# A change to a kernel

A Trainium2 kernel in raw Bass. Each change is traced through the code before it is run; then its result is given, and at the end why.

## The inputs

From the reference program:

~~~python
kernel_name = 'mk_xattn_ffn_d1_seqx_r8_4f8848'
~~~

The reference program's inputs, by name, type and shape:

~~~text
x: float32 [4, 256, 256]
ctx_1024: float32 [4, 256, 128]
L0_xattn_in_proj_w: float32 [256, 128]
L0_xattn_conv_w: float32 [256, 4]
L0_xattn_conv_b: float32 [256]
L0_xattn_x_proj_w: float32 [40, 256]
L0_xattn_dt_proj_w: float32 [256, 8]
L0_xattn_dt_proj_b: float32 [256]
L0_xattn_A_log: float32 [256, 16]
L0_xattn_D: float32 [256]
L0_ffn_sw1: float32 [2, 256, 176]
L0_ffn_sb1: float32 [2, 176]
L0_ffn_sw2: float32 [2, 176, 256]
L0_ffn_sb2: float32 [2, 256]
L0_ffn_rw1: float32 [32, 256, 176]
L0_ffn_rb1: float32 [32, 176]
L0_ffn_rw2: float32 [32, 176, 256]
L0_ffn_rb2: float32 [32, 256]
L0_ffn_router_w: float32 [256, 32]
L0_ffn_router_b: float32 [32]
~~~

## The kernel

This version passes the check below. Parts that the changes do not touch are left out, as marked.

~~~python
from contextlib import ExitStack
import concourse.bass as bass
from concourse import mybir
F32 = mybir.dt.float32
F32R = mybir.dt.float32r
BF16 = mybir.dt.bfloat16
ALU = mybir.AluOpType
ACT = mybir.ActivationFunctionType
AX = mybir.AxisListType
P = 128
B, L, DX = 4, 256, 256
DC_IN = 128
KD = DX // P
NS, DR, KC = 16, 8, 4
NR, NSH, HID, TOPK = 32, 2, 176, 6
NT_S = -(-NSH * HID // P)
NT_R = NR * HID // P
NT = NT_S + NT_R
PAIRS = [[0, 1], [2]] + [[t, t + 1] for t in range(NT_S, NT, 2)]
# ... lines 20 to 25 stand in the diff
LOWEST = -3.0e38
HUGE = 3.0e38
WCH = 4
NW = -(-NT // WCH)
PAR = {}
_at = 0
for _name, _n in (("win", DX), ("cw", KD * KC), ("cb", KD), ("xall", KD * NXA), ("dtw", DX), ("dtb", KD),
                  ("alog", KD * NS), ("dd", KD), ("rw", KD * NR), ("rb", NR), ("b1", NT), ("ident", P)):
    PAR[_name] = (_at, _at + _n)
# ... lines 35 to 44 stand in the diff
    for _k in range(KD):
        _u = 2 * _c + _k
        UNITS += [(("decay", _c, _k), max(_u - 1, 0)), (("bu", _c, _k), _u), (("scan", _c, _k), _u),
# ... lines 48 to 58 stand in the diff
    HEAD += [(("decay", _c, _k), 0) for _k in range(KD)] + [(("bu", _c, _k), 0) for _k in range(KD)]
    HEAD += [(n, 0) for n in ((), ("stats",), ("rs1", "nb1"), ("zz",), ("ez1",), ("ez2",), ("ez3",), ("zmul",))[_c]]
    HEAD += [(("scan", _c, _k), 0) for _k in range(KD)]
    HEAD += [(("C", _c), 0)] + [(("prod", _c, _k), 0) for _k in range(KD)] + [(("piece", _c), 0)]
# ... lines 63 to 74 stand in the diff
            return ctx.enter_context(nc.sbuf_tensor(name, shape, dt))
        def ps(name, shape, dt=F32):
# ... lines 77 to 84 stand in the diff
        w1l = sb("w1l", [P, NT, KD * P], F32R)
# ... lines 86 to 92 stand in the diff
        win, cb, dtb, dd, rb, b1, ident = (pv(n) for n in ("win", "cb", "dtb", "dd", "rb", "b1", "ident"))
        xall = pv("xall").rearrange("p (k m) -> p k m", k=KD)
        cw = pv("cw").rearrange("p (k m) -> p k m", k=KD)
# ... lines 96 to 102 stand in the diff
        st6 = sb("st6", [P, KD, 6])
        mv = sb("mv", [P, KD, 2])
        rs1 = sb("rs1", [P, KD])
        nb1 = sb("nb1", [P, KD])
        cv = sb("cv", [P, KD, L])
        e1 = sb("e1", [P, KD, L])
# ... lines 109 to 113 left out
        sz = sb("sz", [P, KD, L])
# ... lines 115 to 118 left out
        x1 = sb("x1", [P, 2, KD, L])
# ... lines 120 to 124 left out
        xh = sb("xh", [P, 2, KD, L], F32R)
        xl = sb("xl", [P, 2, KD, L], F32R)
        lg = sb("lg", [P, 2, NR + 2])
        m8 = sb("m8", [P, 2, 8])
        nm = sb("nm", [P, 2])
        sink = sb("sink", [P, 1])
        rep = sb("rep", [P, 2, NR + 2])
        ex = sb("ex", [P, 2, NR])
        mask = sb("mask", [P, 2, NR])
        em = sb("em", [P, 2, NR])
# ... lines 135 to 160 stand in the diff
                                                                                        "dve_router_step"))
        act_front_step, act_z_step = sem("act_front_step"), sem("act_z_step")
        aexp_done, aneg_done, const_done = sem("aexp_done"), sem("aneg_done"), sem("const_done")
# ... lines 164 to 172 stand in the diff
        def wait_w2(eng, b, p):
            eng.wait_ge(ld_w2[p % RING], b * (16 * NP // RING) + 16 * (p // RING + 1))
        class Steps:
            def __init__(self, eng, s, per):
                self.eng, self.s, self.n, self.per, self.base = eng, s, per, per, 0
            def start(self, b):
                assert self.n == self.per, self.n
                self.n, self.base = 0, b * self.per
            def did(self, ins):
                ins.then_inc(self.s, 1)
                self.n += 1
            def wait(self):
                self.eng.wait_ge(self.s, self.base + self.n)
            def then(self, ins):
                self.did(ins)
                self.wait()
        def run(eng, pair, step):
            def beside(b, p, this=True, later=True):
                return ([(n, b + 1) for n, at in THIS if this and at == p] +
                        [(n, b + 2) for n, at in NEXT if later and at == p])
            for name, b in HEAD:
                step(name, b)
            for p in range(SKEW):
                pair(0, p, OPEN[p])
            with eng.Fori(0, B - 2) as i:
                for p in range(SKEW, NP):
# ... lines 199 to 205 left out
            for p in range(SKEW, NP):
                pair(B - 1, p, [])
        def before(b, p, d):
            return (b, p - d) if p >= d else (b - 1, p - d + NP)
        def exists(b, p, d):
            return not (type(b) is int and b == 0 and p < d)
        def split(b, p):
            return p in SPLIT or (type(b) is int and b == B - 1)
        def nth_split(b, p):
            return b * len(SPLIT) + sum(split(b, q) for q in range(p + 1))
        def first(b):
            return type(b) is int and b == 0
        def products(b, c):
            return (pr, ya)[c % 2] if first(b) else (pr if c else ya)
        @block.sync
        def _(eng):
            eng.dma_start(par[:, 0:NPAR_EARLY], par_d[:, 0:NPAR_EARLY]).then_inc(ld_early, 16)
            eng.dma_start(ctxT[:, 0], ctx_d[:, 0]).then_inc(ld_early, 16)
            eng.dma_start(xr[:, 0], xr_d[:, 0]).then_inc(ld_xr, 16)
            eng.dma_start(par[:, NPAR_EARLY:], par_d[:, NPAR_EARLY:]).then_inc(ld_par, 16)
            eng.dma_start(small[:], small_d).then_inc(ld_par, 16)
            eng.dma_start(selbc[:], selbc_d).then_inc(ld_sel, 16)
            for b in range(2):
                eng.dma_start(x1[:, b], xT_d[:, :, b, :]).then_inc(ld_xT, 16)
            for i in range(NW):
                a, e = i * WCH, min(NT, (i + 1) * WCH)
# ... lines 232 to 267 stand in the diff
            return bb if type(b) is int and b < 2 else misc
        @block.tensor
        def _(pe):
            def sum_states(c):
                for k in range(KD):
                    for j in range(2):
                        if j == 0:
                            pe.wait_ge(S["prod_done"], c * KD + k + 1)
                        mm = pe.matmul(acc[:, k, :], ident, (pr, ya)[c % 2][:, k, j * L:(j + 1) * L],
                                       start=c + k + j == 0, stop=c == NC - 1 and j == 1, skip_group_check=True)
                mm.then_inc(S["y_added"], 1)
            def step(name, b):
                if name[0] == "B":
# ... lines 281 to 283 left out
                    else:
                        if first(b):
                            pe.wait_ge(ld_sel, 16)
                        pe.wait_ge(S["bcs_done"], b + 1)
                        pe.wait_ge(S["sp_done"], b + 1)
                    for j in range(2):
                        mm = pe.matmul(bb[:, j, :], selbc[:, 2 * c + j:2 * c + j + 1].broadcast_to([96, P]), bcs[:],
                                       start=True, stop=True)
                    mm.then_inc(S["b_ready"], 1)
                elif name[0] == "C":
# ... lines 294 to 296 left out
                    for j in range(2):
                        n = NS + 2 * c + j
                        mm = pe.matmul(cc[:, j, :], selbc[:, n:n + 1].broadcast_to([96, P]), bcs[:],
                                       start=True, stop=True)
                    mm.then_inc(S["c_ready"], 1)
                elif name[0] == "sum":
                    sum_states(name[1])
                elif name == "xin":
# ... lines 305 to 314 stand in the diff
                        pe.wait_ge(ld_par, 32)
                    pe.wait_ge(S["u_done"], b + 1)
                    for k in range(KD):
                        mm = pe.matmul(cc[0:NXA, 0, :], xall[:, k, :], u[:, k, :], start=k == 0, stop=k == KD - 1)
                    mm.then_inc(S["xall_done"], 1)
                elif name == "dt":
                    pe.wait_ge(S["dtl_done"], b + 1)
                    for k in range(KD):
                        mm = pe.matmul(bb[:, k, :], dtw[:, k * P:(k + 1) * P], dtl, start=True, stop=True)
# ... lines 324 to 330 stand in the diff
                    mm.then_inc(S["mean_done"], 1)
                elif name == "var":
                    pe.wait_ge(S["sq_done"], b + 1)
# ... lines 334 to 339 stand in the diff
                        for k in range(KD):
# ... lines 341 to 353 stand in the diff
                    pe.wait_ge(S["w2l_done"], nth_split(b, p))
                else:
                    pe.wait_ge(S["hg_done"], b * NP + p + 1)
                    wait_w2(pe, b, p)
                if p == 0:
                    pe.wait_ge(S["ot_done"], b + 1)
                for i, t in enumerate(PAIRS[p]):
                    for k in range(KD):
                        one = slice(k * P, (k + 1) * P)
# ... lines 363 to 369 stand in the diff
                                           skip_group_check=True)
                mm.then_inc(S["l2_done"], 1)
                if p == B2_AT:
                    for k in range(KD):
                        pe.matmul(acc[:, k, :], b2x[:, k * P:(k + 1) * P], gT[:], start=False, stop=False,
                                  skip_group_check=True)
# ... lines 376 to 402 stand in the diff
                if exists(b, p, SKEW):
                    second_layer(*before(b, p, SKEW))
                for name, at in beside:
                    if name in BEHIND:
                        step(name, at)
            run(pe, pair, step)
            for p in range(NP - SKEW, NP):
                second_layer(B - 1, p)
        @block.scalar
        def _(act):
            fr, zs = Steps(act, act_front_step, 3), Steps(act, act_z_step, 3)
            act.preload_act_table_set("natural_log_exp_and_others")
            todo = list(range(NW))
            def split_w1(n):
                for i in todo[:n]:
                    a, e = i * WCH, min(NT, (i + 1) * WCH)
                    act.wait_ge(ld_w1[i % 2], 16 * (i // 2 + 1))
                    act.activation(w1h[:, a:e, :].rearrange("p t m -> p (t m)"), stage[:, i % 2, 0:(e - a) * KD * P],
                                   ACT.Copy).then_inc(w1h_done, 1)
                del todo[:n]
            def step(name, b):
                if name == "cv0":
                    fr.start(b)
                    if first(b):
# ... lines 427 to 429 left out
                    act.wait_ge(S["xin_done"], b + 1)
                    for k in range(KD):
                        ins = act.activation(cv[:, k, :], xin(b)[:, k, :], ACT.Identity, scale=cw[:, k, KC - 1:KC],
                                             bias=cb[:, k:k + 1])
                    ins.then_inc(S["cv0_done"], 1)
                elif name == "econv":
                    act.wait_ge(S["conv_done"], b + 1)
                    act.activation(e1[:], cv[:], ACT.Exp, scale=-1.0).then_inc(S["econv_done"], 1)
                elif name == "usig":
                    if first(b):
                        act.wait_ge(ld_par, 32)
                        act.activation(aneg[:], pv("alog"), ACT.Exp).then_inc(aexp_done, 1)
                    act.wait_ge(S["uclip_done"], b + 1)
                    fr.then(act.activation(e1[:], e1[:], ACT.Ln))
                    act.activation(e1[:], e1[:], ACT.Exp, scale=-1.0).then_inc(S["usig_done"], 1)
                    if first(b):
                        split_w1(1)
                elif name == "dtl":
                    act.wait_ge(S["xall_done"], b + 1)
                    act.activation(dtl, cc[NBC:NXA, 0, :], ACT.Copy).then_inc(S["dtl_done"], 1)
                    if first(b):
                        split_w1(1)
                elif name == "sp":
                    act.wait_ge(S["dt_done"], b + 1)
                    for k in range(KD):
                        ins = act.activation(sp[:, k, :], bb[:, k, :], ACT.Abs, bias=dtb[:, k:k + 1])
                    fr.then(ins)
                    fr.did(act.activation(sp[:], sp[:], ACT.Exp, scale=-1.0))
                    for k in range(KD):
                        act.activation(v[:, k, :], bb[:, k, :], ACT.Relu, bias=dtb[:, k:k + 1])
                    fr.wait()
                    act.activation(sp[:], sp[:], ACT.Ln, bias=1.0).then_inc(S["sp_done"], 1)
                elif name[0] == "decay":
# ... lines 463 to 465 left out
                    else:
                        act.wait_ge(S["delta_done"], b + 1)
                        if first(b):
                            act.wait_ge(aneg_done, 1)
                    for j in range(2):
                        n = k * NS + 2 * c + j
                        ins = act.activation(dA[:, k, j * L + 1:(j + 1) * L], delta[:, k, 1:L], ACT.Exp,
                                             scale=aneg[:, n:n + 1])
                    ins.then_inc(S["da_ready"], 1)
# ... lines 475 to 478 left out
                elif name == "rs1":
                    zs.start(b)
                    act.wait_ge(S["aggr_done"], b + 1)
                    zs.then(act.activation(rs1[:], mv[:, :, 1], ACT.Ln, bias=epsc[:]))
                    act.activation(rs1[:], rs1[:], ACT.Exp, scale=-0.5).then_inc(S["rs1_done"], 1)
# ... lines 484 to 490 stand in the diff
                    act.wait_ge(S["zz_done"], b + 1)
                    act.wait_ge(S["u_done"], b + 1)
                    zs.did(act.activation(ez[:], sz[:], ACT.Exp, scale=-1.0))
                elif name == "ez2":
                    zs.wait()
                    zs.did(act.activation(ez[:], ez[:], ACT.Ln, bias=1.0))
                elif name == "ez3":
                    zs.wait()
                    act.activation(ez[:], ez[:], ACT.Exp, scale=-1.0).then_inc(S["ez_done"], 1)
                elif name == "r2":
                    act.wait_ge(S["var_done"], b + 1)
                    act.activation(r2, misc[:, 0, :], ACT.Ln, bias=epsc[:]).then_inc(S["lnvar_done"], 1)
                    act.wait_ge(S["lnvar_done"], b + 1)
                    act.activation(r2, r2, ACT.Exp, scale=-0.5).then_inc(S["r2_done"], 1)
# ... lines 505 to 510 stand in the diff
                        ins = act.activation(ex[:, t, :], lg[:, t, 0:NR], ACT.Exp, bias=nm[:, t:t + 1])
                    ins.then_inc(S["ex_done"], 1)
            def pair(b, p, beside):
                if first(b) and p < SKEW:
# ... lines 515 to 521 stand in the diff
                if split(b, p):
# ... lines 523 to 544 stand in the diff
            dve.memset(lg[:], LOWEST).then_inc(S["ot_done"], 1)
            dve.memset(g34[:], 1.0 / NSH).then_inc(S["stored"], 16)
            def step(name, b):
                if name == "taps":
                    fr.start(b)
                    if first(b):
                        dve.wait_ge(ld_early, 32)
                    dve.wait_ge(S["xin_done"], b + 1)
                    dve.wait_ge(S["cv0_done"], b + 1)
                    for s in range(1, KC):
                        if s > 1:
                            fr.wait()
                        for k in range(KD):
                            ins = dve.scalar_tensor_tensor(cv[:, k, s:], xin(b)[:, k, 0:L - s],
                                                           cw[:, k, KC - 1 - s:KC - s], cv[:, k, s:],
                                                           ALU.mult, ALU.add)
                            if s < KC - 1:
                                fr.did(ins)
                    ins.then_inc(S["conv_done"], 1)
                elif name == "uclip":
                    dve.wait_ge(S["econv_done"], b + 1)
                    dve.tensor_scalar(e1[:], e1[:], BIG, 1.0, ALU.min, ALU.add).then_inc(S["uclip_done"], 1)
# ... lines 567 to 573 stand in the diff
                    dve.tensor_tensor(u[:], cv[:], e1[:], ALU.mult).then_inc(S["u_done"], 1)
                elif name == "split":
                    dve.wait_ge(S["xall_done"], b + 1)
                    fr.then(dve.tensor_copy(bcs[:], cc[0:96, 0, :]))
                    fr.then(dve.tensor_tensor(bcr, cc[0:96, 0, :], bcs[:], ALU.subtract))
                    fr.then(dve.tensor_copy(bcm, bcr))
                    dve.tensor_copy(bcs[32:64, :], bcm[32:64, :])
                    dve.tensor_tensor(bcs[64:96, :], bcr[64:96, :], bcm[64:96, :],
                                      ALU.subtract).then_inc(S["bcs_done"], 1)
                elif name == "delta":
                    dve.wait_ge(S["sp_done"], b + 1)
                    fr.then(dve.tensor_tensor(delta[:], v[:], sp[:], ALU.add))
                    dve.tensor_tensor(du[:], delta[:], u[:], ALU.mult).then_inc(S["delta_done"], 1)
                elif name[0] == "bu":
# ... lines 588 to 593 left out
                    dve.tensor_tensor(bu[:, k, :].rearrange("p (j l) -> p j l", j=2), bb[:],
                                      du[:, k:k + 1, :].broadcast_to([P, 2, L]), ALU.mult).then_inc(S["bu_done"], 1)
                elif name[0] == "scan":
# ... lines 597 to 600 left out
                    dve.tensor_tensor_scan(bu[:, k, :], dA[:, k, :], bu[:, k, :], 0.0, ALU.mult,
                                           ALU.add).then_inc(S["scan_done"], 1)
                elif name[0] == "prod":
                    c, k = name[1:]
                    dve.wait_ge(S["c_ready"], b * NC + c + 1)
                    if c > 1:
                        if first(b):
                            dve.wait_ge(S["y_added"], c - 1)
                        else:
                            dve.wait_ge(S["y_folded"], ((b - 1) * NC + c - 2) * KD + k + 1)
                    dve.wait_ge(S["scan_done"], (b * NC + c) * KD + k + 1)
                    dve.tensor_tensor(products(b, c)[:, k, :], bu[:, k, :], cc[:].rearrange("p a b -> p (a b)"),
# ... lines 613 to 621 stand in the diff
                        ins = dve.bn_aggr(mv[:, k, :], st6[:, k, :])
                    ins.then_inc(S["aggr_done"], 1)
                elif name == "nb1":
                    dve.wait_ge(S["rs1_done"], b + 1)
                    dve.scalar_tensor_tensor(nb1[:], mv[:, :, 0], -1.0, rs1[:], ALU.mult,
                                             ALU.mult).then_inc(S["nb1_done"], 1)
                elif name == "zmul":
                    dve.wait_ge(S["ez_done"], b + 1)
                    dve.tensor_tensor(sz[:], sz[:], ez[:], ALU.mult).then_inc(S["zmul_done"], 1)
                elif name == "x1":
                    bk.start(b)
                    if first(b):
                        dve.wait_ge(S["y_added"], NC)
                    else:
                        dve.wait_ge(S["y_folded"], b * NC * KD)
                    dve.wait_ge(ld_xT, b * 16 + 16)
                    ysum = acc if first(b) else y
                    for k in range(KD):
                        bk.did(dve.scalar_tensor_tensor(y[:, k, :], u[:, k, :], dd[:, k:k + 1], ysum[:, k, :], ALU.mult,
                                                        ALU.add))
                    bk.wait()
                    dve.wait_ge(S["zmul_done"], b + 1)
                    bk.then(dve.tensor_tensor(y, y, sz[:], ALU.mult))
                    dve.tensor_tensor(x1[:, b % 2], y, x1[:, b % 2], ALU.add).then_inc(S["x1_done"], 1)
                elif name == "centre":
                    dve.wait_ge(S["mean_done"], b + 1)
                    bk.then(dve.tensor_tensor(xc, x1[:, b % 2], misc[:, 0:1, :].broadcast_to([P, KD, L]), ALU.subtract))
                    dve.tensor_tensor(sq, xc, xc, ALU.mult).then_inc(S["sq_done"], 1)
                elif name == "norm":
# ... lines 651 to 653 left out
                    bk.then(dve.tensor_scalar(n1, n2, -0.5, 1.5, ALU.mult, ALU.add))
                    bk.then(dve.tensor_tensor(n2, n1, r2, ALU.mult))
                    dve.tensor_tensor(xs, xc, n2.rearrange("p (o l) -> p o l", o=1).broadcast_to([P, KD, L]),
                                      ALU.mult).then_inc(S["xs_done"], 1)
                elif name == "xl":
                    dve.wait_ge(S["xh_done"], b + 1)
                    dve.tensor_tensor(xl[:, b % 2], xs, xh[:, b % 2].bitcast(F32), ALU.subtract).then_inc(S["xl_done"], 1)
                elif name == "top":
                    own.start(b)
                    dve.wait_ge(S["logits_done"], b + 1)
                    own.then(dve.tensor_tensor(lg[:, :, 0:NR], misc[:, :, 0:NR],
                                              rb.rearrange("p (o n) -> p o n", o=1).broadcast_to([P, 2, NR]), ALU.add))
                    dve.memset(sink[:], 0.0)
                    for t in range(2):
                        own.did(dve.max(m8[:, t, :], lg[:, t, 0:NR]))
                    own.wait()
                    dve.tensor_scalar(nm[:], m8[:, :, 0], -1.0, None, ALU.mult).then_inc(S["nm_done"], 1)
                elif name == "gates":
                    own.then(dve.memset(m8[:, :, TOPK:8], LOWEST))
                    dve.memset(sink[:], 0.0)
                    for t in range(2):
                        own.did(dve.match_replace(rep[:, t, :], m8[:, t, :], lg[:, t, :], HUGE))
                    own.wait()
                    own.then(dve.tensor_tensor(mask[:], rep[:, :, 0:NR], lg[:, :, 0:NR], ALU.not_equal))
                    dve.wait_ge(S["ex_done"], b + 1)
                    own.then(dve.tensor_tensor(em[:], ex[:], mask[:], ALU.mult))
# ... lines 680 to 697 stand in the diff
                if exists(b, p, 1) and split(*before(b, p, 1)):
                    lower_h(*before(b, p, 1))
                if p == SKEW - 1 and exists(b, p, SKEW):
                    final(*before(b, p, SKEW)[:1])
                for name, at in beside:
                    step(name, at)
# ... lines 704 to 715 stand in the diff
        def _(pool):
            todo = list(range(NW))
            def split_w1(n):
                for i in todo[:n]:
                    a, e = i * WCH, min(NT, (i + 1) * WCH)
                    pool.wait_ge(w1h_done, i + 1)
                    pool.tensor_tensor(w1l[:, a:e, :].rearrange("p t m -> p (t m)"),
                                       stage[:, i % 2, 0:(e - a) * KD * P],
                                       w1h[:, a:e, :].rearrange("p t m -> p (t m)").bitcast(F32),
                                       ALU.subtract).then_inc(w1l_done, 1)
# ... lines 726 to 746 left out
            def pair(b, p, beside):
                for name, at in beside:
                    step(name, at)
                if split(b, p):
                    n = len(PAIRS[p])
                    pool.wait_ge(S["w2h_done"], nth_split(b, p))
                    pool.tensor_tensor(w2l[:, p % 4, 0:n, :], w2[:, p % RING, 0:n, :],
                                       w2h[:, p % 4, 0:n, :].bitcast(F32), ALU.subtract).then_inc(S["w2l_done"], 1)
            run(pool, pair, step)
def kernel(**inputs):
    import ml_dtypes
    import numpy as np
    import concourse.bacc as bacc
    from concourse.bass_utils import run_bass_kernel_spmd
    def get(n):
        return np.asarray(inputs[n])
    def halves(a):
        return a.reshape((KD, P) + a.shape[1:]).swapaxes(0, 1)
    x = get("x")
    xa = {k: get("L0_xattn_" + k) for k in ("in_proj_w", "conv_w", "conv_b", "x_proj_w", "dt_proj_w", "dt_proj_b",
                                            "A_log", "D")}
    ff = {k: get("L0_ffn_" + k) for k in ("sw1", "sb1", "sw2", "sb2", "rw1", "rb1", "rw2", "rb2", "router_w",
                                          "router_b")}
    f32 = x.dtype
# ... lines 771 to 783 stand in the diff
    par = np.zeros((P, NPAR), f32)
    def put(name, a):
        par[:, PAR[name][0]:PAR[name][1]] = a.reshape(P, -1)
    put("win", xa["in_proj_w"].T)
    put("xall", np.concatenate([xp[:, :, DR:]] * 3 + [xp[:, :, :DR]], axis=2))
# ... lines 789 to 793 left out
    put("dd", halves(xa["D"]))
    put("rw", halves(ff["router_w"]))
    put("rb", np.broadcast_to(ff["router_b"], (P, NR)))
    put("b1", b1.reshape(NT, P).T)
    put("ident", np.eye(P, dtype=f32))
# ... lines 799 to 806 stand in the diff
        "in_xr": halves(x.transpose(1, 0, 2)).swapaxes(1, 2),
        "in_ctx": get("ctx_1024").transpose(2, 0, 1),
        "in_par": par,
# ... lines 810 to 823 stand in the diff
~~~

## The check

Each version is built for the chip and then run in the instruction-level simulator with its race detector on. The run must end, and the outputs must be finite and agree with the reference within bounds. A version can fail by a data race, a semaphore race, a deadlock, NaN or inf, wrong values, a read of memory that it has not written, or a refusal by the build. The simulator fills memory that was never written with NaN and refuses most reads of bytes that still belong to an earlier tile.

## Change 1, to the kernel above

~~~diff
--- before.py
+++ after.py
@@ -20,6 +20,9 @@
 NP = len(PAIRS)
 NPR = NT_R // 2
 NC = NS // 2
+NSINGLE = NR // 2
+REM = HID - P
+NREM = NR * REM // P
 NBC = 3 * 2 * NS
 NXA = NBC + DR
 EPS = 1e-5
@@ -35,10 +38,13 @@
     _at += _n
 NPAR = _at
 NPAR_EARLY = PAR["cb"][1]
-TURN_AT = 1
+ZB = 4
+GRING = 4
 SKEW = 3
 RING = 6
 B2_AT = 4
+SINGLE0 = NP - NPR
+REMPARTS = 10
 UNITS = []
 for _c in range(NC):
     UNITS += [(("B", _c), 2 * _c), (("C", _c), 2 * _c + 1)]
@@ -48,11 +54,18 @@
                   (("prod", _c, _k), _u), (("fold", _c, _k), _u)]
 ZGATE = [("stats", 2), ("rs1", 3), ("nb1", 4), ("zz", 5), ("ez1", 6), ("ez2", 7), ("ez3", 8), ("zmul", 10)]
 BACK = [("yfold", 16), ("x1", 17), ("mean", 18), ("centre", 19), ("var", 20), ("r2", 20), ("norm", 20), ("logits", 21),
-        ("xh", 21), ("xl", 21), ("top", 21), ("ex", 22), ("gates", 22)]
+        ("xh", 21), ("xl", 21), ("top", 21), ("ex", 22), ("gates", 22), ("turn", 23)]
 THIS = UNITS + ZGATE + BACK
 NEXT = [("xin", 14), ("cv0", 15), ("taps", 16), ("econv", 17), ("uclip", 17), ("usig", 18), ("u", 19), ("xall", 20),
         ("dtl", 21), ("split", 21), ("dt", 21), ("sp", 22), ("delta", 23)]
-BEHIND = ("mean", "logits", "xall", "dt")
+BEHIND = ("mean", "logits", "xall", "dt", "turn")
+SEGMENTS = []
+for _e in range(NR):
+    _at = _e * REM
+    while _at < (_e + 1) * REM:
+        _to = min((_e + 1) * REM, (_at // P + 1) * P)
+        SEGMENTS.append((_e, _at // P, _at % P, _to - _at))
+        _at = _to
 HEAD = [(n, 0) for n in ("xin", "cv0", "taps", "econv", "uclip", "usig", "u", "xall", "dtl", "dt", "split", "sp", "delta")]
 for _c in range(NC):
     HEAD += [(("B", _c), 0)]
@@ -63,12 +76,12 @@
     HEAD += [(("sum", _c - 1), 0)] if _c else []
 HEAD += [("rest", 0), ("xin", 1), ("cv0", 1), (("sum", NC - 1), 0), ("x1", 0), ("taps", 1), ("mean", 0), ("centre", 0),
          ("econv", 1), ("uclip", 1), ("usig", 1), ("var", 0), ("r2", 0), ("norm", 0), ("u", 1), ("xh", 0), ("logits", 0),
-         ("xl", 0), ("top", 0), ("ex", 0), ("gates", 0)]
+         ("xl", 0), ("top", 0), ("ex", 0), ("gates", 0), ("turn", 0)]
 OPEN = [[("xall", 1), ("dtl", 1), ("split", 1)], [("dt", 1), ("sp", 1), ("delta", 1)],
         [(n, 1) for q in range(SKEW) for n, at in THIS if at == q]]
 SPLIT = []
 BIG = 2.0 ** 63
-def xattn_ffn_kernel(nc: bass.Bass, xT_d, xr_d, ctx_d, par_d, small_d, w1_d, w2_d, selg_d, selbc_d, out_d):
+def xattn_ffn_kernel(nc: bass.Bass, xT_d, xr_d, ctx_d, par_d, small_d, w1_d, w2_d, selbc_d, gates_d, out_d):
     ctx = ExitStack()
     with ctx:
         def sb(name, shape, dt=F32):
@@ -77,8 +90,8 @@
             return ctx.enter_context(nc.psum_tensor(name, shape, dt))
         def sem(name):
             return ctx.enter_context(nc.semaphore(name))
-        xr = sb("xr", [P, B, KD, DX])
-        ctxT = sb("ctxT", [P, B, L])
+        xr = sb("xr", [P, 2, KD, DX])
+        ctxT = sb("ctxT", [P, 2, L])
         par = sb("par", [P, NPAR])
         small = sb("small", [NR + NSH, DX])
         w1h = sb("w1h", [P, NT, KD * P], F32R)
@@ -86,7 +99,8 @@
         w2 = sb("w2", [P, RING, 2, DX])
         w2l = sb("w2l", [P, 4, 2, DX], F32R)
         w2h = sb("w2h", [P, 4, 2, DX], F32R)
-        selg = sb("selg", [3 * NR, NT_R, P], BF16)
+        gone = sb("gone", [P, GRING, 2, L])
+        grem = sb("grem", [P, NREM, L])
         selbc = sb("selbc", [3 * 2 * NS, 2 * NS], BF16)
         def pv(name):
             return par[:, PAR[name][0]:PAR[name][1]]
@@ -96,7 +110,6 @@
         rw = pv("rw").rearrange("p (k m) -> p k m", k=KD)
         dtw = pv("dtw")[NBC:NXA, :]
         b2x = small[:]
-        identb = sb("identb", [P, P], BF16)
         meanw = sb("meanw", [P, P])
         aneg = sb("aneg", [P, KD * NS])
         epsc = sb("epsc", [P, 1])
@@ -135,26 +148,22 @@
         sm = sb("sm", [P, 2])
         rsm = sb("rsm", [P, 2])
         g34 = sb("g34", [P, 2, NR + NSH])
-        gr = sb("gr", [P, 2, NR])
-        g3 = sb("g3", [P, 2, 3, NR], BF16)
-        gst = sb("gst", [3 * NR, L], BF16)
         gT = sb("gT", [NR + NSH, L])
         stage = sb("stage", [P, 2, WCH * KD * P])
         hg = stage[:].rearrange("p h (a b l) -> p (h a) b l", a=2, b=2)
-        hh = sb("hh", [P, 4, 2, L], F32R)
-        hl = sb("hl", [P, 4, 2, L], F32R)
-        z = [ps(f"z{i}", [P, 2, L]) for i in range(2)]
-        gb = [ps(f"gb{i}", [P, 2, L]) for i in range(2)]
+        hh = sb("hh", [P, SKEW, 2, L], F32R)
+        hl = sb("hl", [P, SKEW, 2, L], F32R)
+        z = [ps(f"z{i}", [P, 2, L]) for i in range(ZB)]
         acc = ps("acc", [P, KD, L])
         bb = ps("bb", [P, 2, L])
         cc = ps("cc", [P, 2, L])
         misc = ps("misc", [P, 2, L])
-        miscb = misc[:].rearrange("p a b -> p (a b)").bitcast(BF16)
         ld_early = sem("ld_early")
-        ld_ctx, ld_par, ld_xr, ld_xT, ld_sel, ld_selg = (sem(n) for n in
-                                                         ("ld_ctx", "ld_par", "ld_xr", "ld_xT", "ld_sel", "ld_selg"))
+        ld_ctx, ld_par, ld_xr, ld_xT, ld_sel, ld_rem = (sem(n) for n in
+                                                         ("ld_ctx", "ld_par", "ld_xr", "ld_xT", "ld_sel", "ld_rem"))
         ld_w1 = [sem(f"ld_w1_{i}") for i in range(2)]
         ld_w2 = [sem(f"ld_w2_{i}") for i in range(RING)]
+        ld_g = [sem(f"ld_g_{i}") for i in range(GRING)]
         w1h_done, w1l_done = sem("w1h_done"), sem("w1l_done")
         dve_front_step, dve_z_step, dve_back_step, dve_router_step = (sem(n) for n in ("dve_front_step", "dve_z_step",
                                                                                         "dve_back_step",
@@ -164,9 +173,9 @@
         names = ["xin_done", "conv_done", "econv_done", "u_done", "xall_done", "dtl_done", "bcs_done", "dt_done",
                  "v_done", "sp_done", "delta_done", "zz_done", "ez_done", "zmul_done", "b_ready", "c_ready", "bu_done", "da_ready",
                  "scan_done", "prod_done", "y_folded", "x1_done", "xs_done", "mean_done", "sq_done", "var_done", "r2_done",
-                 "xh_done", "xl_done", "logits_done", "nm_done", "ex_done", "g3_done", "turned", "gates_done",
-                 "z_ready", "relu_done", "hg_done", "ot_done", "stored", "lnvar_done", "aggr_done", "rs1_done", "nb1_done",
-                 "cv0_done", "y_added", "uclip_done", "usig_done", "gb_ready", "hh_done", "hl_done", "w2h_done", "w2l_done",
+                 "xh_done", "xl_done", "logits_done", "nm_done", "ex_done", "g34_done", "turned", "gates_done",
+                 "z_ready", "relu_done", "hg_done", "ot_done", "stored", "spilled", "lnvar_done", "aggr_done", "rs1_done", "nb1_done",
+                 "cv0_done", "y_added", "uclip_done", "usig_done", "hh_done", "hl_done", "w2h_done", "w2l_done",
                  "l2_done"]
         S = {n: sem(n) for n in names}
         block = ctx.enter_context(nc.Block())
@@ -232,36 +241,61 @@
                 if i >= 2:
                     eng.wait_ge(w1l_done, i - 1)
                 if i == 4:
-                    eng.dma_start(ctxT[:, 1:], ctx_d[:, 1:]).then_inc(ld_ctx, 16)
+                    eng.dma_start(ctxT[:, 1], ctx_d[:, 1]).then_inc(ld_ctx, 16)
                 eng.dma_start(stage[:, i % 2, 0:(e - a) * KD * P].rearrange("p (t m) -> p t m", m=KD * P),
                               w1_d[:, a:e, :]).then_inc(ld_w1[i % 2], 16)
-            eng.dma_start(selg[:], selg_d).then_inc(ld_selg, 16)
             def load_w2(p):
                 t, n = PAIRS[p][0], len(PAIRS[p])
                 eng.dma_start(w2[:, p % RING, 0:n, :], w2_d[:, t:t + n, :]).then_inc(ld_w2[p % RING], 16)
             for p in range(RING):
                 load_w2(p)
-            eng.dma_start(xr[:, 1:], xr_d[:, 1:]).then_inc(ld_xr, 16)
+            def load_xr(b):
+                eng.dma_start(xr[:, b % 2], xr_d[:, b]).then_inc(ld_xr, 16)
             def store(b):
                 eng.wait_ge(S["ot_done"], b + 2)
                 eng.dma_start(out_d[:, :, b, :], x1[:, b % 2]).then_inc(S["stored"], 16)
             def next_w2(b, p):
                 eng.wait_ge(S["l2_done"], b * NP + p + 1)
                 load_w2((p + RING) % NP)
-            def next_x(b):
-                eng.wait_ge(S["stored"], 16 * b + 16)
-                eng.dma_start(x1[:, (b + 1) % 2], xT_d[:, :, b + 1, :]).then_inc(ld_xT, 16)
-            for p in range(NP):
-                next_w2(0, p)
-            store(0)
-            with eng.Fori(1, B - 1) as i:
+            def gate_one(b, p):
+                e = 2 * (p - SINGLE0)
+                eng.dma_start(gone[:, p % GRING], gates_d[b % 2, e:e + 2, :].rearrange("(o e) l -> o e l", o=1).broadcast_to(
+                    [P, 2, L])).then_inc(ld_g[p % GRING], 16)
+            def gate_rem(b, part):
+                for e, t, at, n in SEGMENTS[part::REMPARTS]:
+                    eng.dma_start(grem[at:at + n, t, :], gates_d[b % 2, e:e + 1, :].broadcast_to([n, L])).then_inc(ld_rem, 16)
+            load_xr(1)
+            for b in range(B):
+                eng.wait_ge(S["gates_done"], b + 1)
+                eng.dma_start(gates_d[b % 2], gT[0:NR, :]).then_inc(S["spilled"], 16)
+                if b:
+                    eng.wait_ge(S["hg_done"], b * NP)
+                eng.wait_ge(S["spilled"], 16 * b + 16)
+                for p in range(SINGLE0, SINGLE0 + GRING):
+                    gate_one(b, p)
                 for p in range(NP):
-                    if p == 2:
-                        next_x(i)
-                    next_w2(i, p)
-                store(i)
-            for p in range(NP - RING):
-                next_w2(B - 1, p)
+                    if SINGLE0 <= p < SINGLE0 + NSINGLE - GRING:
+                        eng.wait_ge(S["hg_done"], b * NP + p + 1)
+                        gate_one(b, p + GRING)
+                    if 4 <= p < 4 + REMPARTS:
+                        gate_rem(b, p - 4)
+                    if p == SKEW and b:
+                        store(b - 1)
+                    if p == SKEW + 4 and 0 < b < B - 1:
+                        eng.wait_ge(S["stored"], 16 * b + 16)
+                        eng.dma_start(x1[:, (b + 1) % 2], xT_d[:, :, b + 1, :]).then_inc(ld_xT, 16)
+                    if p == 8 and b + 2 < B:
+                        eng.wait_ge(S["zz_done"], b + 1)
+                        load_xr(b + 2)
+                    if p == 6 and b == 0:
+                        eng.wait_ge(S["xin_done"], 2)
+                        for f in range(2, B):
+                            eng.dma_start(ctxT[:, f % 2], ctx_d[:, f]).then_inc(ld_ctx, 16)
+                    if p >= SKEW:
+                        if b < B - 1 or p - SKEW < NP - RING:
+                            next_w2(b, p - SKEW)
+                    elif b:
+                        next_w2(b - 1, p - SKEW + NP)
             store(B - 1)
             eng.wait_ge(S["stored"], 16 * (B + 1))
         def xin(b):
@@ -305,10 +339,10 @@
                     if first(b):
                         pe.wait_ge(ld_early, 32)
                     else:
-                        pe.wait_ge(ld_ctx, 16)
+                        pe.wait_ge(ld_ctx, 16 * b)
                         pe.wait_ge(S["bu_done"], NC * KD)
                     for k in range(KD):
-                        mm = pe.matmul(xin(b)[:, k, :], win[:, k * P:(k + 1) * P], ctxT[:, b, :], start=True, stop=True)
+                        mm = pe.matmul(xin(b)[:, k, :], win[:, k * P:(k + 1) * P], ctxT[:, b % 2, :], start=True, stop=True)
                     mm.then_inc(S["xin_done"], 1)
                 elif name == "xall":
                     if first(b):
@@ -324,7 +358,7 @@
                     mm.then_inc(S["dt_done"], 1)
                 elif name == "mean":
                     if first(b):
-                        pe.wait_ge(const_done, 4)
+                        pe.wait_ge(const_done, 3)
                     pe.wait_ge(S["x1_done"], b + 1)
                     for k in range(KD):
                         mm = pe.matmul(misc[:, 0, :], meanw[:], x1[:, b % 2, k, :], start=k == 0, stop=k == KD - 1)
@@ -334,6 +368,11 @@
                     for k in range(KD):
                         mm = pe.matmul(misc[:, 0, :], meanw[:], sq[:, k, :], start=k == 0, stop=k == KD - 1)
                     mm.then_inc(S["var_done"], 1)
+                elif name == "turn":
+                    pe.wait_ge(S["g34_done"], b + 1)
+                    for t in range(2):
+                        mm = pe.matmul(misc[0:NR + NSH, 1, t * P:(t + 1) * P], g34[:, t, :], ident, start=True, stop=True)
+                    mm.then_inc(S["turned"], 1)
                 elif name == "logits":
                     pe.wait_ge(S["xs_done"], b + 1)
                     for t in range(2):
@@ -341,13 +380,6 @@
                             mm = pe.matmul(misc[:, t, 0:NR], xs[:, k, t * P:(t + 1) * P], rw[:, k, :],
                                            start=k == 0, stop=k == KD - 1)
                     mm.then_inc(S["logits_done"], 1)
-            def turn(b):
-                pe.wait_ge(S["g3_done"], b + 1)
-                for t in range(2):
-                    pe.transpose(miscb[0:3 * NR, t * P:(t + 1) * P], g3[:, t].rearrange("p a b -> p (a b)"), identb[:])
-                for t in range(2):
-                    mm = pe.transpose(misc[0:NR + NSH, 1, t * P:(t + 1) * P], g34[:, t, :], ident)
-                mm.then_inc(S["turned"], 1)
             def second_layer(b, p):
                 if split(b, p):
                     pe.wait_ge(S["hl_done"], nth_split(b, p))
@@ -363,7 +395,8 @@
                         parts = [(w2[:, p % RING, i, one], hg[:, p % 4, i, :])]
                         if split(b, p):
                             lo, hi = w2l[:, p % 4, i, one], w2h[:, p % 4, i, one]
-                            parts = [(lo, hh[:, p % 4, i, :]), (hi, hl[:, p % 4, i, :]), (hi, hh[:, p % 4, i, :])]
+                            parts = [(lo, hh[:, p % SKEW, i, :]), (hi, hl[:, p % SKEW, i, :]),
+                                     (hi, hh[:, p % SKEW, i, :])]
                         for n, (weights, h) in enumerate(parts):
                             last = p == NP - 1 and i + 1 == len(PAIRS[p]) and n + 1 == len(parts)
                             mm = pe.matmul(acc[:, k, :], weights, h, start=t + k + n == 0, stop=last,
@@ -376,27 +409,18 @@
             def pair(b, p, beside):
                 if p == 0:
                     pe.wait_ge(S["xl_done"], b + 1)
-                if exists(b, p, 2):
-                    pe.wait_ge(S["hg_done"], b * NP + p - 1)
+                if exists(b, p, ZB - 1):
+                    pe.wait_ge(S["relu_done"], b * NP + p - ZB + 2)
                 for i, t in enumerate(PAIRS[p]):
                     if t % WCH == 0:
                         pe.wait_ge(w1l_done, t // WCH + 1)
                     for k in range(KD):
                         one = slice(k * P, (k + 1) * P)
                         xh_, xl_ = xh[:, b % 2, k, :], xl[:, b % 2, k, :]
-                        pe.matmul(z[p % 2][:, i, :], w1l[:, t, one], xh_, start=k == 0, stop=False)
-                        pe.matmul(z[p % 2][:, i, :], w1h[:, t, one], xl_, start=False, stop=False)
-                        mm = pe.matmul(z[p % 2][:, i, :], w1h[:, t, one], xh_, start=False, stop=k == KD - 1)
+                        pe.matmul(z[p % ZB][:, i, :], w1l[:, t, one], xh_, start=k == 0, stop=False)
+                        pe.matmul(z[p % ZB][:, i, :], w1h[:, t, one], xl_, start=False, stop=False)
+                        mm = pe.matmul(z[p % ZB][:, i, :], w1h[:, t, one], xh_, start=False, stop=k == KD - 1)
                 mm.then_inc(S["z_ready"], 1)
-                if PAIRS[p][0] >= NT_S:
-                    if PAIRS[p][0] == NT_S:
-                        pe.wait_ge(ld_selg, 16)
-                        pe.wait_ge(S["gates_done"], b + 1)
-                    for i, t in enumerate(PAIRS[p]):
-                        mm = pe.matmul(gb[p % 2][:, i, :], selg[:, t - NT_S, :], gst[:], start=True, stop=True)
-                    mm.then_inc(S["gb_ready"], 1)
-                if p == TURN_AT:
-                    turn(b)
                 for name, at in beside:
                     if name not in BEHIND:
                         step(name, at)
@@ -484,7 +508,7 @@
                 elif name == "zz":
                     act.wait_ge(S["nb1_done"], b + 1)
                     for k in range(KD):
-                        ins = act.activation(sz[:, k, :], xr[:, b, k, :], ACT.Identity, scale=rs1[:, k:k + 1],
+                        ins = act.activation(sz[:, k, :], xr[:, b % 2, k, :], ACT.Identity, scale=rs1[:, k:k + 1],
                                              bias=nb1[:, k:k + 1])
                     ins.then_inc(S["zz_done"], 1)
                 elif name == "ez1":
@@ -505,6 +529,9 @@
                 elif name == "xh":
                     act.wait_ge(S["xs_done"], b + 1)
                     act.activation(xh[:, b % 2], xs, ACT.Copy).then_inc(S["xh_done"], 1)
+                elif name == "turn":
+                    act.wait_ge(S["turned"], b + 1)
+                    act.activation(gT[:], misc[0:NR + NSH, 1, :], ACT.Copy).then_inc(S["gates_done"], 1)
                 elif name == "ex":
                     act.wait_ge(S["nm_done"], b + 1)
                     for t in range(2):
@@ -515,7 +542,7 @@
                     act.wait_ge(w1l_done, NW)
                 act.wait_ge(S["z_ready"], b * NP + p + 1)
                 for i, t in enumerate(PAIRS[p]):
-                    ins = act.activation(hg[:, p % 4, i, :], z[p % 2][:, i, :], ACT.Relu, bias=b1[:, t:t + 1])
+                    ins = act.activation(hg[:, p % 4, i, :], z[p % ZB][:, i, :], ACT.Relu, bias=b1[:, t:t + 1])
                 ins.then_inc(S["relu_done"], 1)
                 if exists(b, p, 1) and split(*before(b, p, 1)):
                     upper_h(*before(b, p, 1))
@@ -523,22 +550,19 @@
                     n = len(PAIRS[p])
                     wait_w2(act, b, p)
                     act.activation(w2h[:, p % 4, 0:n, :], w2[:, p % RING, 0:n, :], ACT.Copy).then_inc(S["w2h_done"], 1)
-                if p == TURN_AT:
-                    act.wait_ge(S["turned"], b + 1)
-                    act.activation(gst[:], miscb[0:3 * NR, 0:L], ACT.Copy)
-                    act.activation(gT[:], misc[0:NR + NSH, 1, :], ACT.Copy).then_inc(S["gates_done"], 1)
                 for name, at in beside:
                     step(name, at)
             def upper_h(b, p):
                 n = len(PAIRS[p])
                 act.wait_ge(S["hg_done"], b * NP + p + 1)
-                act.activation(hh[:, p % 4, 0:n], hg[:, p % 4, 0:n], ACT.Copy).then_inc(S["hh_done"], 1)
+                act.activation(hh[:, p % SKEW, 0:n], hg[:, p % 4, 0:n], ACT.Copy).then_inc(S["hh_done"], 1)
             run(act, pair, step)
+            act.wait_ge(S["l2_done"], B * NP - SKEW)
             upper_h(B - 1, NP - 1)
         @block.vector
         def _(dve):
             fr, zs = Steps(dve, dve_front_step, 8), Steps(dve, dve_z_step, 2)
-            bk, own = Steps(dve, dve_back_step, 8), Steps(dve, dve_router_step, 15)
+            bk, own = Steps(dve, dve_back_step, 8), Steps(dve, dve_router_step, 10)
             dve.memset(epsc[:], EPS).then_inc(const_done, 1)
             dve.memset(meanw[:], 1.0 / DX).then_inc(const_done, 1)
             dve.memset(dA[:].rearrange("p k (j l) -> p (k j) l", j=2)[:, :, 0:1], 0.0).then_inc(const_done, 1)
@@ -567,7 +591,6 @@
                 elif name == "u":
                     if first(b):
                         dve.wait_ge(ld_par, 32)
-                        dve.tensor_copy(identb[:], ident).then_inc(const_done, 1)
                         dve.wait_ge(aexp_done, 1)
                         dve.tensor_scalar(aneg[:], aneg[:], -1.0, None, ALU.mult).then_inc(aneg_done, 1)
                     dve.wait_ge(S["usig_done"], b + 1)
@@ -613,9 +636,9 @@
                                       ALU.mult).then_inc(S["prod_done"], 1)
                 elif name == "stats":
                     zs.start(b)
-                    dve.wait_ge(ld_xr, 16 if first(b) else 32)
-                    for k in range(KD):
-                        zs.did(dve.bn_stats(st6[:, k, :], xr[:, b, k, :]))
+                    dve.wait_ge(ld_xr, 16 * (b + 1))
+                    for k in range(KD):
+                        zs.did(dve.bn_stats(st6[:, k, :], xr[:, b % 2, k, :]))
                     zs.wait()
                     dve.memset(sink[:], 0.0)
                     for k in range(KD):
@@ -680,18 +703,18 @@
                     own.then(dve.tensor_reduce(sm[:], em[:], AX.X, ALU.add))
                     own.then(dve.reciprocal(rsm[:], sm[:]))
                     for t in range(2):
-                        own.did(dve.tensor_scalar(g34[:, t, 0:NR], em[:, t, :], rsm[:, t:t + 1], None, ALU.mult))
-                    own.wait()
-                    own.then(dve.tensor_copy(g3[:, :, 0, :], g34[:, :, 0:NR]))
-                    own.then(dve.tensor_tensor(gr[:], g34[:, :, 0:NR], g3[:, :, 0, :], ALU.subtract))
-                    own.then(dve.tensor_copy(g3[:, :, 1, :], gr[:]))
-                    dve.tensor_tensor(g3[:, :, 2, :], gr[:], g3[:, :, 1, :], ALU.subtract).then_inc(S["g3_done"], 1)
+                        ins = dve.tensor_scalar(g34[:, t, 0:NR], em[:, t, :], rsm[:, t:t + 1], None, ALU.mult)
+                    ins.then_inc(S["g34_done"], 1)
             def pair(b, p, beside):
                 dve.wait_ge(S["relu_done"], b * NP + p + 1)
                 n = len(PAIRS[p])
-                if PAIRS[p][0] >= NT_S:
-                    dve.wait_ge(S["gb_ready"], b * NPR + p - (NP - NPR) + 1)
-                    ins = dve.tensor_tensor(hg[:, p % 4], hg[:, p % 4], gb[p % 2][:], ALU.mult)
+                if p >= SINGLE0 + NSINGLE:
+                    r = 2 * (p - SINGLE0 - NSINGLE)
+                    dve.wait_ge(ld_rem, (b + 1) * 16 * len(SEGMENTS))
+                    ins = dve.tensor_tensor(hg[:, p % 4], hg[:, p % 4], grem[:, r:r + 2, :], ALU.mult)
+                elif p >= SINGLE0:
+                    dve.wait_ge(ld_g[p % GRING], b * (16 * NSINGLE // GRING) + 16 * ((p - SINGLE0) // GRING + 1))
+                    ins = dve.tensor_tensor(hg[:, p % 4], hg[:, p % 4], gone[:, p % GRING], ALU.mult)
                 else:
                     ins = dve.tensor_scalar(hg[:, p % 4, 0:n], hg[:, p % 4, 0:n], 1.0 / NSH, None, ALU.mult)
                 ins.then_inc(S["hg_done"], 1)
@@ -704,12 +727,13 @@
             def lower_h(b, p):
                 n = len(PAIRS[p])
                 dve.wait_ge(S["hh_done"], nth_split(b, p))
-                dve.tensor_tensor(hl[:, p % 4, 0:n], hg[:, p % 4, 0:n], hh[:, p % 4, 0:n].bitcast(F32),
+                dve.tensor_tensor(hl[:, p % SKEW, 0:n], hg[:, p % 4, 0:n], hh[:, p % SKEW, 0:n].bitcast(F32),
                                   ALU.subtract).then_inc(S["hl_done"], 1)
             def final(b):
                 dve.wait_ge(S["l2_done"], b * NP + NP)
                 dve.tensor_tensor(x1[:, b % 2], acc[:], x1[:, b % 2], ALU.add).then_inc(S["ot_done"], 1)
             run(dve, pair, step)
+            dve.wait_ge(S["l2_done"], B * NP - SKEW)
             lower_h(B - 1, NP - 1)
             final(B - 1)
         @block.gpsimd
@@ -771,13 +795,15 @@
     ns, off = NSH * HID, NT_S * P
     w1 = np.zeros((DX, NT * P), f32)
     w1[:, :ns] = ff["sw1"].transpose(1, 0, 2).reshape(DX, -1)
-    w1[:, off:] = ff["rw1"].transpose(1, 0, 2).reshape(DX, -1)
+    order = np.arange(NR * HID).reshape(NR, HID)
+    order = np.concatenate([order[:, :P].ravel(), order[:, P:].ravel()])
+    w1[:, off:] = ff["rw1"].transpose(1, 0, 2).reshape(DX, -1)[:, order]
     w2 = np.zeros((NT * P, DX), f32)
     w2[:ns] = ff["sw2"].reshape(-1, DX)
-    w2[off:] = ff["rw2"].reshape(-1, DX)
+    w2[off:] = ff["rw2"].reshape(-1, DX)[order]
     b1 = np.zeros((NT * P,), f32)
     b1[:ns] = ff["sb1"].reshape(-1)
-    b1[off:] = ff["rb1"].reshape(-1)
+    b1[off:] = ff["rb1"].reshape(-1)[order]
     w1 = w1.reshape(KD, P, NT, P).transpose(1, 2, 0, 3).reshape(P, NT, KD * P)
     w2 = w2.reshape(NT, P, DX).transpose(1, 0, 2)
     xp = halves(xa["x_proj_w"].T)
@@ -799,8 +825,6 @@
     small = np.zeros((NR + NSH, DX), f32)
     small[:NR] = ff["rb2"]
     small[NR:] = ff["sb2"]
-    expert = np.arange(NR * HID) // HID
-    selg = np.tile((expert[None, :] == np.arange(NR)[:, None]), (3, 1)).astype(ml_dtypes.bfloat16)
     selbc = np.tile(np.eye(2 * NS), (3, 1)).astype(ml_dtypes.bfloat16)
     arrays = {
         "in_xT": halves(x.transpose(2, 0, 1)),
@@ -810,14 +834,14 @@
         "in_small": small,
         "in_w1": w1,
         "in_w2": w2,
-        "in_selg": selg.reshape(3 * NR, NT_R, P),
         "in_selbc": selbc,
     }
     arrays = {k: np.ascontiguousarray(a) for k, a in arrays.items()}
     nc = bacc.Bacc("TRN2", target_bir_lowering=False, num_devices=1, dynamic_dma_scratch_size=1024)
     args = [nc.dram_tensor(k, a.shape, mybir.dt.from_np(a.dtype), kind="ExternalInput").ap() for k, a in arrays.items()]
     out = nc.dram_tensor("out_0", (P, KD, B, L), F32, kind="ExternalOutput").ap()
-    xattn_ffn_kernel(nc, *args, out)
+    gates = nc.dram_tensor("gates", (2, NR, L), F32).ap()
+    xattn_ffn_kernel(nc, *args, gates, out)
     r = run_bass_kernel_spmd(nc, [arrays], core_ids=[0])
     o = r.results[0]["out_0"]
     return np.ascontiguousarray(o.transpose(2, 3, 1, 0).reshape(B, L, DX))
~~~

### Trace

1. The hunks in order, facts only.
- Constants: NSINGLE, REM, NREM, ZB, GRING, SINGLE0, REMPARTS and SEGMENTS are new; `turn` becomes a step, last in BACK, BEHIND and HEAD.
- Signature: `selg_d` goes, `gates_d` (DRAM, 2 slots) arrives.
- SBUF: xr and ctxT drop to 2 slots; gone and grem are added; selg, identb, gr, g3 and gst go; hh and hl drop to SKEW slots.
- PSUM: z grows to 4, gb goes.
- Semaphores: ld_rem, ld_g, spilled and g34_done in; ld_selg, gb_ready and g3_done out.
- Sync queue: one unrolled loop over b with spill, gate loads, x, xr, ctx, w2 and stores.
- PE: ctx wait, const wait 3, turn by matmul, hh index, relu wait, gb matmuls removed.
- ACT: xr index, turn copy, z index, hh index, a last l2 wait.
- DVE: own count 10, identb copy gone, stats wait, gate multiply from SBUF, hl index, a last l2 wait.
- Host: expert hidden units permuted; gates tensor added.

2. Numbers. NT_S=3, NT_R=44, NT=47. The pairs are [0,1], [2] and 22 more, so NP=24 and SINGLE0=2. NSINGLE=16 covers p=2..17, which is 32 full tiles. REM=48 and NREM=1536/128=12 tiles, which is p=18..23. At p=18 r=0, at p=23 r=10, so `grem[:, r:r+2]` ends at 12, in bounds.

3. Do weights and gates agree? `order` places each expert's first 128 units, then each expert's last 48, and is applied to w1, w2 and b1 alike. Pair p holds experts 2(p-2) and the next, which is `e` in `gate_one`. A remainder unit of expert e sits at e*48, as SEGMENTS counts. Tile boundaries number 11, of which 384, 768 and 1152 fall on expert ends, so there are 32+8=40 segments. `[part::10]` for parts 0..9 takes each once. The values agree.

4. Space. Added: gone 8192, grem 12288, total 20480 bytes. Removed: xr 4096, ctxT 2048, selg 11264, identb 256, gr 256, g3 384, gst 512, hh and hl 4096, total 22912. SBUF shrinks. PSUM has z 4 plus acc, bb, cc and misc, eight banks of 2 KiB, the count of the Trainium skill's PSUM page.

5. Does DVE ever wait for a gate not issued? Before the p loop sync issues p=2..5; at p=2..13 it waits `hg_done >= b*NP + p + 1` and issues p+4, up to 17. The slot `gone[:, p % 4]` was read by exactly that multiply. Expected ld_g: 64b+16*((p-2)//4+1); p=2 gives 16, p=17 gives 64, and at b=1, p=2 gives 80. Each slot has one DMA in flight, so a wait has one meaning. At the next b, `hg_done, b * NP` precedes the first four refills.

6. grem: parts go out at p=4..13, used from p=18. The wait `(b + 1) * 16 * 40` needs every increment of the batch, 640 then 1280, so partial counts cannot meet it. The next batch's refills follow `hg_done, b * NP`. WAR is closed.

7. gates_d: the spill is waited by `spilled, 16*b+16` before any read. Its slot is reused at b+2; the readers of b fed ld_g and ld_rem, DVE waited on them, and sync waited `hg_done` for all of b during b+1. Ordered.

8. PE lost its `gates_done` wait. Who protects gT at B2_AT=4? second_layer(b,4) waits hg_done (or hl_done behind it) for p=4; that multiply waited ld_g, issued after `spilled` and `gates_done`. It is closed transitively. Overwrite of gT by turn(b+1): `turned` follows PE's earlier gT matmul, and the spill's read was finished before DVE's ld_g wait, hence before g34_done(b+1).

9. turn itself: lhsT g34 [128,34], ident [128,128], out `misc[0:34,1,...]` of 128 columns, fp32, legal. Columns 32..33 come from the g34 memset, before g34_done on DVE. The two `start=True` writes are disjoint and never accumulate onto each other, so cleared bits do no harm. DVE read the logits before g34_done. The next PE write of misc is xin at p=14, or mean at p=18 where no xin follows, after PE waited an hg_done that descends from gates_done; ACT's read is over. In pair(b,23) PE runs turn behind second_layer(b,20), and needs gates from DVE's p=22; no cycle.

10. own steps: top 3, gates 1+2+1+1+1+1=7, total 10, as declared. const_done: epsc, meanw and dA give 3.

11. z ring: pair p waits relu_done >= p-2 (b=0), while slot p%4 needs only p-3. At p=3 the wait is 1. NP=24 is divisible by 4, so the ring continues over b. Removing the old hg wait does not expose hg: relu(p) overwrites hg of p-4, and z_ready(p) follows second_layer(p-4), issued in pair(p-1), in PE's program order. The skill's TensorE page has matmuls complete in that order.

12. hh with 3 slots: upper_h(p) runs in ACT pair(p+1), after z_ready(p+1). second_layer(p-3), which read the slot, is in PE pair(p), earlier. For the tail, upper_h(3,23) has no later z_ready; it waits 96-3=93 = 72+21, meaning p=20 is done. The same wait stands on DVE for hl. 23%3=20%3=2, so the wait is needed and exact.

13. Sync order against w2. At (b,p>=3) it loads p+3 after l2 of p-3; at p=0..2 it does 21..23 of b-1. At b=3 loads stop at p=20, for pair 23. ACT at (3,3) needs w2 of pair 3, issued at (3,0) after l2(2,21), done in PE pair(3,0). No circle. store(b-1) at p=3 waits ot_done b+1, given by DVE's final in pair(b,2) after its hg increment. Sync at p=2 waits only that increment and l2(b-1,23), from PE pair(b,2). Closed.

14. x: x(b+1) loads at p=7, after `stored >= 16*b+16`; the memset's 16 plus b stores make that exact. xr(b+2) loads at p=8 after zz_done b+1; zz(b) was the last reader of that slot. stats(b) waits 16*(b+1). stats(2), in pair(1,2), uses the load issued at (0,8). xr(1) adds to the same semaphore on which stats(0) waits 16, a mixed-count question taken next.

15. ctx: at b=0, p=6 f=2 and f=3 go out together on ld_ctx after xin_done 2, so slots 0 and 1 are free. xin(2) waits 32 of an eventual 48. The skill's DMA page warns that two DMAs sharing one semaphore can fill such a count. Does the check flag it? The kernel that passes has the same shape: two ld_xT loads issued back to back, and x1(0) waits 16. For this checker it is evidence that such a shape can pass, not proof. xin(2) runs at p=14, well after p=6, so data timing in a run is comfortable.

16. The gates argument order `*args, gates, out` matches `selbc_d, gates_d, out_d`. Broadcast sources on DRAM are reads, and each destination element is named once. Some PE and ACT step lines are left out; nothing printed shows them relying on gb_ready or on g3_done.

17. Weighing. No certain fault appears. The riskiest new access is gT and the gate ring, closed by `eng.wait_ge(S["spilled"], 16 * b + 16)` and the ld_g waits. The residual doubt is the shared count of ld_ctx in step 15. The forecast is that it passes.

Verdict before the run: it passes the check (chance of passing: 80 in 100).

### Result

The version passed the check. It also gave the right result on a Trainium2 chip.

## Why change 1 passed

A near version failed with a data race:

~~~text
RaceCondition: Single-core race (core 0)
WRITE(hh) without proper synchronization with prior op READ(hh) which is PE instruction #1882, but this WRITE is only synchronized with PE instructions through #1876.
Prior Instruction I-2536 :  PE Matmult out=[dt.float32@acc_set+256:[[512, 128], [1, 256]]] in=[dt.float32r@hh_set+1024:[[1536, 128], [1, 256]], dt.float32r@w2h_set+128:[[2048, 128], [1, 128]]] start_tensor_calc=False stop_tensor_calc=False tile_size=(128, 128) tile_position=(0, 0) 
[cut]
~~~

From that version to this one:

~~~diff
--- before.py
+++ after.py
@@ -558,4 +558,5 @@
                 act.activation(hh[:, p % SKEW, 0:n], hg[:, p % 4, 0:n], ACT.Copy).then_inc(S["hh_done"], 1)
             run(act, pair, step)
+            act.wait_ge(S["l2_done"], B * NP - SKEW)
             upper_h(B - 1, NP - 1)
         @block.vector
@@ -733,4 +734,5 @@
                 dve.tensor_tensor(x1[:, b % 2], acc[:], x1[:, b % 2], ALU.add).then_inc(S["ot_done"], 1)
             run(dve, pair, step)
+            dve.wait_ge(S["l2_done"], B * NP - SKEW)
             lower_h(B - 1, NP - 1)
             final(B - 1)
~~~

It holds because each access to the narrowed `hh` ring is ordered. `hh` now has `SKEW` = 3 slots, so `upper_h` of pair p overwrites the slot read by `second_layer` of pair p-3. Inside `run`, ACT calls `upper_h(p)` after `z_ready` of pair p+1, which PE raises after `second_layer(p-3)`.

The tail has no such pair. ACT's last `z_ready` wait (96) is met before PE issues `second_layer(3, 20)`, yet `upper_h(B - 1, NP - 1)` writes slot 23 % 3 = 2 = 20 % 3. `act.wait_ge(S["l2_done"], B * NP - SKEW)` waits for 93 = 72 + 21, the completion of pair 20.

The near version lacks it, and the message fits. The read is at `hh_set+1024`, slot 2 at 512 elements a slot, with `w2h_set+128`, slot 0 = 20 % 4. The WRITE is likely `upper_h(3, 23)`; the message does not name it. With four slots, the old kernel's slot 3 was last read by pair 19, whose reads precede the last `z_ready`.

The DVE wait guards `hl` alike, though `hh_done` at 24 already follows ACT's wait. The rule, reuse only once the last reader is known complete, comes from the code and the message.

The trace in hindsight. The forecast was right. Step 12 decided it: it found the tail with no later `z_ready` and counted 93 for pair 20, the very wait whose lack gives the near version's race.

Step 14 is false in "a mixed-count question taken next": step 15 takes `ld_ctx`, and `ld_xr` is never closed. `stats(0)` waits 16 and `load_xr(1)` adds to the same semaphore.

The result shows that the checker accepts the `ld_ctx` wait in this kernel, where `xin(2)` waits 32 of an eventual 48 after PE has waited on `ld_w2` for pair 10, a load that sync issues after both ctx loads. The DMA page warns of partial counts of two loads in flight on one semaphore; here the wait on `ld_w2` comes first, and by that page each engine's increment lands only after its earlier writes, so both ctx loads have landed. Step 16 leaned in part on left-out lines.

To carry over. When a ring of slots shrinks to the pipeline's skew, check the calls after the loop separately: the semaphore that orders slot reuse inside the loop may have no later increment there.
